# A change to a kernel

A Trainium2 kernel in Tile. Each change is traced through the code before it is run; then its result is given, and at the end why.

## The inputs

The reference program's inputs, by name, type and shape:

~~~text
L0_attn_u: float32 [2, 1024, 128]
L0_attn_W_in: float32 [772, 128]
L0_attn_conv_w: float32 [512, 4]
L0_attn_conv_b: float32 [512]
L0_attn_dt_bias: float32 [4]
L0_attn_A_log: float32 [4]
L0_attn_D: float32 [4]
L0_attn_norm_weight: float32 [256]
L0_attn_W_out: float32 [128, 256]
L0_ffn_w1: float32 [8, 128, 64]
L0_ffn_b1: float32 [8, 64]
L0_ffn_w2: float32 [8, 64, 128]
L0_ffn_b2: float32 [8, 128]
L0_ffn_centroids: float32 [8, 128]
L0_ffn_w_route: float32 [8, 128]
L1_attn_Wq: float32 [128, 128]
L1_attn_Wk: float32 [128, 128]
L1_attn_Wv: float32 [128, 128]
L1_attn_Wb: float32 [128]
L1_attn_ln_g: float32 [128]
L1_attn_ln_b: float32 [128]
L1_ffn_router_w: float32 [8, 128]
L1_ffn_experts_bias: float32 [8]
L1_ffn_w1: float32 [8, 128, 256]
L1_ffn_w3: float32 [8, 128, 256]
L1_ffn_w2: float32 [8, 256, 128]
L1_ffn_sw1: float32 [1, 128, 256]
L1_ffn_sw3: float32 [1, 128, 256]
L1_ffn_sw2: float32 [1, 256, 128]
L2_attn_ln_g: float32 [128]
L2_attn_ln_b: float32 [128]
L2_attn_w_qkv: float32 [128, 384]
L2_attn_b_qkv: float32 [384]
L2_attn_w_gate: float32 [128, 128]
L2_attn_b_gate: float32 [128]
L2_attn_w_proj: float32 [128, 128]
L2_attn_b_proj: float32 [128]
L2_ffn_norm1_w: float32 [128]
L2_ffn_Wq: float32 [128, 128]
L2_ffn_Wk: float32 [128, 32]
L2_ffn_Wv: float32 [128, 32]
L2_ffn_Wo: float32 [128, 128]
L2_ffn_norm2_w: float32 [128]
L2_ffn_router_w: float32 [128, 8]
L2_ffn_router_b: float32 [8]
L2_ffn_W1: float32 [8, 128, 512]
L2_ffn_b1: float32 [8, 512]
L2_ffn_W2: float32 [8, 128, 512]
L2_ffn_b2: float32 [8, 512]
L2_ffn_W3: float32 [8, 512, 128]
L2_ffn_b3: float32 [8, 128]
L3_attn_norm_w: float32 [128]
L3_attn_op_w: float32 [128, 128]
L3_attn_op_b: float32 [128]
L3_attn_f_in_w: float32 [514, 64]
L3_attn_f_conv_w: float32 [384, 4]
L3_attn_f_conv_b: float32 [384]
L3_attn_f_dt_bias: float32 [2]
L3_attn_f_A_log: float32 [2]
L3_attn_f_D: float32 [2]
L3_attn_f_gnorm_w: float32 [128]
L3_attn_f_outp_w: float32 [64, 128]
L3_attn_b_in_w: float32 [514, 64]
L3_attn_b_conv_w: float32 [384, 4]
L3_attn_b_conv_b: float32 [384]
L3_attn_b_dt_bias: float32 [2]
L3_attn_b_A_log: float32 [2]
L3_attn_b_D: float32 [2]
L3_attn_b_gnorm_w: float32 [128]
L3_attn_b_outp_w: float32 [64, 128]
L3_ffn_router_w: float32 [16, 128]
L3_ffn_router_bias: float32 [16]
L3_ffn_up_proj: float32 [16, 128, 64]
L3_ffn_gate_proj: float32 [16, 128, 64]
L3_ffn_down_proj: float32 [16, 64, 128]
L3_ffn_sh_gate: float32 [128, 128]
L3_ffn_sh_up: float32 [128, 128]
L3_ffn_sh_down: float32 [128, 128]
~~~

## The kernel

This version passes the check below. Parts that the changes do not touch are left out, as marked.

~~~python
from contextlib import ExitStack
import numpy as np
import concourse.bacc as bacc
import concourse.bass as bass
import concourse.tile as tile
from concourse import mybir
from concourse.bass_utils import run_bass_kernel_spmd
F32 = mybir.dt.float32
F32R = mybir.dt.float32r
I32 = mybir.dt.int32
AF = mybir.ActivationFunctionType
ALU = mybir.AluOpType
AX = mybir.AxisListType
PSUM = bass.MemoryType.PSUM
DRAM = bass.MemoryType.DRAM
P = 128
NB, SEQ = 2, 1024
T = NB * SEQ
NT = T // P
TPB = SEQ // P
G = 4
NG = NT // G
LATE = [b * NG // NB + n for n in range(NG // NB) for b in range(NB)]
# ... lines 24 to 29 left out
        self.parts, self.at, self.n = [], {}, 0
# ... lines 31 to 35 left out
        self.at[name] = (rows, self.n, dims)
# ... lines 37 to 42 left out
        self.t, self.at = t, pack.at
# ... lines 44 to 77 left out
def pack_l0(i):
# ... lines 79 to 91 left out
    k.add("wr", np.asarray(i["L0_ffn_w_route"]).T)
# ... lines 93 to 105 left out
def pack_l1(i):
# ... lines 107 to 112 left out
        same = row // (2 * b) == col // (2 * b)
# ... lines 114 to 120 left out
    k.add("wr", np.asarray(i["L1_ffn_router_w"]).T)
    k.add("br", rows_to_all(i["L1_ffn_experts_bias"]))
# ... lines 123 to 126 left out
def pack_l2(i):
# ... lines 128 to 136 left out
    half = P // 2
    theta = f(1.0) / f(10000.0) ** (np.arange(half, dtype=f) / f(half))
    ang = np.arange(SEQ, dtype=f)[:, None] * theta[None, :].astype(f)
    ang = ang.astype(f).reshape(TPB, P, half).transpose(1, 0, 2)
# ... lines 141 to 159 left out
    k.add("wr", i["L2_ffn_router_w"])
    k.add("br", rows_to_all(i["L2_ffn_router_b"]))
# ... lines 162 to 173 left out
def pack_l3(i):
# ... lines 175 to 190 left out
    k.add("wr", np.asarray(i["L3_ffn_router_w"]).T)
    k.add("br", rows_to_all(i["L3_ffn_router_bias"]))
# ... lines 193 to 213 left out
class Kern:
    def __init__(self, tc, c):
        self.tc, self.nc, self.c = tc, tc.nc, c
        self.turn = 0
        self.table, self.users = None, []
    def phase(self, name):
        table = self.nc.scalar.preload_act_table_set(name)
        for op in self.users or [self.table] * (self.table is not None):
            self.behind(table, op)
        self.table, self.users = table, []
    def act(self, out, in_, func, **kw):
        op = self.nc.scalar.activation(out, in_, func, **kw)
        if self.table is not None:
# ... lines 227 to 239 left out
    def copy(self, out, in_):
        self.turn += 1
        if self.turn % 2:
# ... lines 243 to 277 left out
    def normalise(self, pool, ps, x, xn, xT, xs=None, ms=None):
        for g in range(NG):
            mv, rs = self.moments(pool, lambda j: x[:, g * G + j, :], G, 1e-5, "ln")
            if ms is not None:
# ... lines 282 to 285 left out
            if xs is not None:
# ... lines 287 to 307 left out
    def top2(self, pool, lg, E):
# ... lines 309 to 311 left out
        cur, found = lg, []
# ... lines 313 to 327 left out
    def behind(self, op, first):
        self.tc.add_manual_dep(op.ins, first.ins.name, mybir.DependencyInfo(mybir.DependencyClass.NoSync, mybir.DependencyReason.SCHED_ONLY), reason="order")
# ... lines 330 to 341 left out
    def group_logits(self, ps, tag, lg, xT, g, w, bias, E):
        pl = ps.tile([P, G, E], F32, name="plg", tag=tag)
        for j in range(G):
            i = g * G + j
            self.mm(pl[:, j, :], xT[:, i * P : (i + 1) * P], w)
        self.nc.vector.tensor_add(grp(lg, g), pl, bias.unsqueeze(1).to_broadcast([P, G, E]))
    def logits(self, pool, ps, xT, w, bias, E):
# ... lines 349 to 351 left out
        lg = pool.tile([P, NT, E], F32, name="lg", tag="lg")
        self.nc.vector.tensor_add(lg, pl, bias.unsqueeze(1).to_broadcast([P, NT, E]))
        return lg
    def add_scaled(self, acc, i, out, w):
        self.nc.vector.scalar_tensor_tensor(acc[:, i, :], out, w, acc[:, i, :], ALU.mult, ALU.add)
class StateSpace:
    def __init__(self, K, pool, ps, parts):
        self.K, self.pool, self.ps, self.parts = K, pool, ps, parts
        for k, m in enumerate(parts):
            m["state"], m["halo"], m["front"], m["decay"], m["key"] = {}, {}, {}, {}, k
    def steps(self, dt):
        K, pool, ps, parts = self.K, self.pool, self.ps, self.parts
# ... lines 364 to 377 left out
        for k, m in enumerate(parts):
            na = m.get("rate")
            if na is None:
# ... lines 381 to 388 left out
    def stacked(self, units):
        K, ps = self.K, self.ps
# ... lines 391 to 393 left out
        for m, b, n in units:
# ... lines 395 to 397 left out
            l0 = (self.start(m, b, n) - b * TPB) * P
# ... lines 399 to 418 left out
    def front(self, units, busy=False):
        nc, K, ps = self.K.nc, self.K, self.ps
# ... lines 421 to 448 left out
        for (m, b, n), (_, xr, _, _, _) in zip(units, made):
            if n < TPB // G - 1:
# ... lines 451 to 461 left out
    def start(m, b, n):
        return b * TPB + (TPB // G - 1 - n if m["back"] else n) * G
    def decay(self, m, b, n, home, bufs, busy=False):
        K, ps = self.K, self.ps
# ... lines 466 to 472 left out
        bank = lambda name, shape=[P, W]: ps.tile(shape, F32, name=name, tag="ps")
# ... lines 474 to 493 left out
    def unit(self, m, b, n, busy=False):
        K, ps = self.K, self.ps
# ... lines 496 to 504 left out
        bank = lambda name, shape=[P, W]: ps.tile(shape, F32, name=name, tag="ps")
# ... lines 506 to 532 left out
        order = range(G - 1, -1, -1) if back else range(G)
        for a, j in enumerate(order):
            states.append((j, state))
            if n == TPB // G - 1 and a == G - 1:
# ... lines 537 to 540 left out
            for k in range(nx):
                if state is None:
                    nc.vector.tensor_copy(new[:, k, :], pst[:, k, :])
                    continue
                for h in range(2):
                    half = slice(64 * h, 64 * h + 64)
                    nc.vector.scalar_tensor_tensor(new[:, k, half], state[:, k, half], m["dec"][:, i0 + j, 2 * k + h : 2 * k + h + 1], pst[:, k, half], ALU.mult, ALU.add)
# ... lines 548 to 552 left out
        for k in range(nx):
            py = bank("py")
            for j in range(G):
                for h in range(2):
                    half = slice(64 * h, 64 * h + 64)
                    K.mm(py[half, j * P : (j + 1) * P], xdt[:, k, j, half], E[:, j, 2 * k + h, :])
            nc.vector.scalar_tensor_tensor(y[:, k, :], xs[:, k, :], m["D"][:, k : k + 1], py, ALU.mult, ALU.add)
            live = [(j, st) for j, st in states if st is not None]
# ... lines 561 to 582 left out
def together(*parts):
    live = list(parts)
    while live:
        live = [p for p in live if next(p, p) is not p]
def grp(a, g):
    return a[:, g * G : (g + 1) * G, :]
def layer0(K, x, xn, xT, w, e):
    nc, tc, c = K.nc, K.tc, K.c
    with ExitStack() as es:
        pa = es.enter_context(tc.tile_pool(name="a0", bufs=1))
        pf = es.enter_context(tc.tile_pool(name="f0", bufs=1))
        sa = es.enter_context(tc.tile_pool(name="sa0", bufs=5, space=PSUM))
        sf = es.enter_context(tc.tile_pool(name="sf0", bufs=3, space=PSUM))
        K.phase("sqrt_and_others")
        ms = pf.tile([P, NT], F32, name="ms")
        K.normalise(pf, sf, x, xn, xT, None, ms)
# ... lines 599 to 604 left out
        pcn = sf.tile([P, 8], F32, name="pcn", tag="ps")
        K.mm(pcn, cn, c["ident"][:8, :8])
        wr = pf.tile([P, 20], F32, name="wr")
        nc.vector.tensor_copy(wr[:, :8], pcn)
        nc.vector.tensor_copy(wr[:, 8:16], w["wr"])
        nc.vector.tensor_copy(wr[:, 16:], w["wdt"])
        pl = sf.tile([P, NT, 20], F32, name="pl", tag="ps")
        for i in range(NT):
            K.mm(pl[:, i, :], xT[:, i * P : (i + 1) * P], wr)
# ... lines 614 to 625 left out
        for n in range(TPB // G):
            space.front([(m, b, n) for b in range(NB)])
        K.phase("exp_and_others")
        space.steps(pl[:, :, 16:])
        together(*(space.decay(m, b, 0, pa, 2) for b in range(NB)))
# ... lines 631 to 634 left out
        lg = pf.tile(big, F32, name="lg")
        nc.vector.tensor_mul(lg, pl[:, :, :8], rn.unsqueeze(2).to_broadcast(big))
        nc.vector.tensor_add(lg, lg, pl[:, :, 8:16])
        m1, m2, _ = K.top2(pf, lg, 8)
        keep = pf.tile(big, F32, name="keep")
        gates = pf.tile(big, F32, name="gates")
        nc.vector.tensor_tensor(keep, lg, m2.unsqueeze(2).to_broadcast(big), ALU.is_ge)
        nc.vector.tensor_sub(gates, lg, m1.unsqueeze(2).to_broadcast(big))
# ... lines 643 to 659 left out
        def experts(g):
            pt = sf.tile([32, G, P], F32, name="pgt", tag="ps")
# ... lines 662 to 666 left out
            hT = []
            for k in range(4):
                ph = sf.tile([P, 512], F32, name="ph", tag="ps")
                K.mm(ph, e["w1"][:, k * P : (k + 1) * P], xT[:, g * 512 : (g + 1) * 512])
                hT.append(pf.tile([P, 512], F32, name="hT", bufs=6))
                K.act(hT[k], ph, AF.Gelu, bias=e["b1"][:, k : k + 1])
                pg = sf.tile([P, 512], F32, name="pg", tag="ps")
                K.mm(pg, spread[:, k * P : (k + 1) * P], gT.rearrange("p a b -> p (a b)"))
                nc.vector.tensor_mul(hT[k], hT[k], pg)
            po = sf.tile([P, G, P], F32, name="po", tag="ps")
            for j in range(G):
                for k in range(4):
                    K.mm(po[:, j, :], hT[k][:, j * P : (j + 1) * P], e["w2"][:, k, :], k == 0, False)
# ... lines 680 to 682 left out
        for n in range(TPB // G):
            if n:
                K.phase("exp_and_others")
                together(*(space.decay(m, b, n, pa, 2) for b in range(NB)))
                K.phase("gelu_and_others")
            together(*(space.unit(m, b, n) for b in range(NB)))
            for g in LATE[n * NB : n * NB + NB]:
# ... lines 690 to 695 left out
        K.table, K.users = None, []
def layer1(K, x, xn, xT, w, inp):
    nc, tc, c = K.nc, K.tc, K.c
    four = [P, G, P]
    with ExitStack() as es:
        pa = es.enter_context(tc.tile_pool(name="a1", bufs=1))
        pg = es.enter_context(tc.tile_pool(name="g1", bufs=1))
        pf = es.enter_context(tc.tile_pool(name="f1", bufs=1))
        sa = es.enter_context(tc.tile_pool(name="sa1", bufs=4, space=PSUM))
        sf = es.enter_context(tc.tile_pool(name="sf1", bufs=4, space=PSUM))
        K.normalise(pf, sf, x, xn, xT, inp["lists"][0])
        with tc.tile_pool(name="r1", bufs=1) as pr:
            m1, m2, hot = K.top2(pr, K.logits(pr, sf, xT, w["wr"], w["br"], 8), 8)
            d = Dispatch(K, pf, pr, sf, hot, 8, P, inp["lists"])
# ... lines 710 to 716 left out
        def block(n0):
# ... lines 718 to 729 left out
            pt = sf.tile([P, 2, P], F32, name="pxb", tag="ps")[:, :m, :]
# ... lines 731 to 734 left out
            pgt = sf.tile([P, 2, 2, P], F32, name="pgb", tag="ps")[:, :m]
            put = sf.tile([P, 2, 2, P], F32, name="pub", tag="ps")[:, :m]
# ... lines 737 to 744 left out
            po = sf.tile([P, 2, P], F32, name="pob", tag="ps")[:, :m, :]
# ... lines 746 to 758 left out
        def shared(g):
            rhs = xT[:, g * 512 : (g + 1) * 512]
            hT = pe.tile([P, 2, 512], F32, name="hT")
            for k in range(2):
                pgt = sf.tile([P, 512], F32, name="pgt", tag="ps")
                put = sf.tile([P, 512], F32, name="put", tag="ps")
# ... lines 765 to 768 left out
                nc.vector.tensor_mul(hT[:, k, :], sg, put)
            po = sf.tile(four, F32, name="po", tag="ps")
            for j in range(G):
                for k in range(2):
                    K.mm(po[:, j, :], hT[:, k, j * P : (j + 1) * P], t2[:, k, :], k == 0, k == 1)
# ... lines 774 to 866 left out
        S = [None] * NB
        def scan(t):
            for b in range(NB):
                i = b * TPB + t
# ... lines 871 to 881 left out
                if t < TPB - 1:
# ... lines 883 to 890 left out
        def close(g):
            mv, rs = K.moments(pg, lambda j: o[:, g * G + j, :], G, 1e-5, "lo", True)
            for j in range(G):
                i = g * G + j
                nc.vector.tensor_scalar(o[:, i, :], o[:, i, :], mv[:, j, 0:1], rs[:, j : j + 1], ALU.subtract, ALU.mult)
            nc.gpsimd.tensor_mul(grp(o, g), grp(o, g), w["g"].unsqueeze(1).to_broadcast(four))
            nc.gpsimd.tensor_add(grp(o, g), grp(o, g), w["b"].unsqueeze(1).to_broadcast(four))
        together(*(delta(g, b) for b, g in enumerate(LATE[:NB])))
        for n0 in range(0, d.n, 2):
            block(n0)
        for t in range(G):
            scan(t)
        together(*(delta(g, b) for b, g in enumerate(LATE[NB:])))
        for g in LATE[:NB]:
            close(g)
        for t in range(G, TPB):
            scan(t)
        for g in LATE[NB:]:
            close(g)
        for g in range(NG):
            shared(g)
        K.table, K.users = None, []
        for g in LATE:
            d.fetch(pe, acc, g, w12)
            K.act(grp(acc, g), grp(acc, g), AF.Silu)
            nc.vector.tensor_mul(grp(acc, g), grp(acc, g), grp(o, g))
            nc.vector.tensor_add(grp(x, g), grp(x, g), grp(acc, g))
def layer2(K, x, xn, xT, w, inp):
    nc, tc, c = K.nc, K.tc, K.c
    four = [P, G, P]
    flat = lambda a: a.rearrange("p a b -> p (a b)")
    with ExitStack() as es:
        keep = es.enter_context(tc.tile_pool(name="k2", bufs=1))
        s = keep.tile([P, NT, P], F32, name="s")
        h = keep.tile([P, NT, P], F32, name="h")
        hT = keep.tile([P, T], F32, name="hnT")
        rs = keep.tile([P, NT], F32, name="rs")
        lg = keep.tile([P, NT, 8], F32, name="lg")
        r2 = keep.tile([P, NT], F32, name="r2")
        normed = {}
        def norm(gs):
            for i in range(gs[0] * G, gs[-1] * G + G):
                K.sumsq(keep, rs[:, i : i + 1], h[:, i, :])
            at = slice(gs[0] * G, gs[-1] * G + G)
            K.powers(rs[:, at], rs[:, at], 1.0 / P, 1e-6)
            for g in gs:
                normed[g] = keep.tile(four, F32, name="hn", bufs=2)
                for j in range(G):
                    i = g * G + j
                    nc.vector.scalar_tensor_tensor(normed[g][:, j, :], h[:, i, :], rs[:, i : i + 1], w["n2"], ALU.mult, ALU.mult)
                nc.sync.dma_start(inp["lists"][0].rearrange("(i p) d -> p i d", p=P)[:, g * G : (g + 1) * G, :], normed[g])
        def hidden_columns(g, ps, tag):
            pt = ps.tile(four, F32, name="tp", tag=tag)
            for j in range(G):
                nc.tensor.transpose(pt[:, j, :], normed[g][:, j, :], c["ident"])
            K.copy(hT[:, g * G * P : (g + 1) * G * P], flat(pt))
        with ExitStack() as e1:
            pf = e1.enter_context(tc.tile_pool(name="f2", bufs=1))
            K.phase("sqrt_and_others")
            seqs = [Attention(K, pf, xn, w, h, b) for b in range(NB)]
            ms = keep.tile([P, NT], F32, name="ms")
            with tc.tile_pool(name="sn2", bufs=8, space=PSUM) as sn, tc.tile_pool(name="p2", bufs=1) as pp:
                n1 = w["n1"].rearrange("p (f two) -> p f two", two=2)
                turn = {}
                for n, a in (("cos", 0), ("sin", 0), ("cos", 1), ("sin", 1)):
                    turn[n, a] = pp.tile([P, TPB, 64], F32, name=f"{n}{a}")
                    nc.gpsimd.tensor_mul(turn[n, a], w[n], n1[:, :, a].unsqueeze(1).to_broadcast([P, TPB, 64]))
                K.normalise(pp, sn, x, xn, xT, None, ms)
                K.rsqrt(r2, ms, 1.0, 1e-5)
                for a in seqs:
                    a.prepare(pp, sn, ms, turn)
            for rate, log in inp["rates"]:
                nc.scalar.activation(rate, log, AF.Exp)
            pl = e1.enter_context(tc.tile_pool(name="l2", bufs=1))
            for a in seqs:
                a.loop = pl
            K.phase("natural_log_exp_and_others")
            with tc.manual_schedule(engines={mybir.EngineType.PE}):
                with ExitStack() as e3:
                    sm = e3.enter_context(tc.tile_pool(name="sm2", bufs=3, space=PSUM))
# ... lines 971 to 979 stand in the diff
        with ExitStack() as e2:
            pa = e2.enter_context(tc.tile_pool(name="a2", bufs=1))
# ... lines 982 to 991 stand in the diff
                w12 = K.pair_softmax(pf, K.lead(pf, m1, m2, d.last))
            pe = e2.enter_context(tc.tile_pool(name="e2", bufs=1))
            linear = linear_attention(K, pa, sa, xT, r2, w, s)
            turns = [0, 0, d.n // 2, d.n - 1]
            loaded = {}
            def load_rows(n):
                loaded[n] = pf.tile([P, 2, P], F32, name="xb", bufs=3)
                for r in range(2):
                    d.load(loaded[n][:, r, :], 2 * n + r)
            for n in range(d.n):
                for m in range(0 if n == 0 else n + 2, min(n + 3, d.n)):
                    load_rows(m)
                for _ in range(turns.count(n)):
                    next(linear)
                t = pf.tile([P, inp["rows"].shape[2]], F32, name="tw", bufs=3)
                d.weights(t, n, inp["rows"])
                xb = loaded.pop(n)
                pt = sf.tile([P, 2, P], F32, name="pxb", tag="ps")
                for r in range(2):
                    nc.tensor.transpose(pt[:, r, :], xb[:, r, :], c["ident"])
                xbT = pf.tile([P, 2 * P], F32, name="xbT", bufs=2)
                K.copy(xbT, flat(pt))
                hh = pe.tile([P, 4, 2 * P], F32, name="hh", bufs=2)
                for k0 in (0, 2):
                    p1 = sf.tile([P, 2, 2 * P], F32, name="p1", tag="ps")
                    p2 = sf.tile([P, 2, 2 * P], F32, name="p2", tag="ps")
                    for k in (k0, k0 + 1):
                        K.mm(p1[:, k - k0, :], t[:, k * P : (k + 1) * P], xbT)
                        K.mm(p2[:, k - k0, :], t[:, 512 + k * P : 512 + (k + 1) * P], xbT)
                        sg = pf.tile([P, 2 * P], F32, name="sg", bufs=3)
                        nc.scalar.activation(sg, p1[:, k - k0, :], AF.Silu, bias=t[:, 1536 + k : 1537 + k])
                        nc.vector.scalar_tensor_tensor(hh[:, k, :], p2[:, k - k0, :], t[:, 1540 + k : 1541 + k], sg, ALU.add, ALU.mult)
                po = sf.tile([P, 2, P], F32, name="po", tag="ps")
                for r in range(2):
                    for k in range(4):
                        K.mm(po[:, r, :], hh[:, k, r * P : (r + 1) * P], t[:, 1024 + k * P : 1024 + (k + 1) * P], k == 0, k == 3)
                yb = pf.tile([P, 2, P], F32, name="yb", bufs=3)
                nc.vector.tensor_add(yb, po, t[:, 1544:].unsqueeze(1).to_broadcast([P, 2, P]))
                for r in range(2):
                    d.store(yb[:, r, :], 2 * n + r)
            K.table, K.users = None, []
            for g in range(NG):
                d.fetch(pe, h, g, w12)
                K.act(grp(h, g), grp(h, g), AF.Silu)
                nc.vector.tensor_mul(grp(h, g), grp(h, g), grp(s, g))
                nc.vector.tensor_add(grp(x, g), grp(x, g), grp(h, g))
class Dispatch:
    def __init__(self, K, keep, pool, ps, chosen, E, R, lists, room=None):
        self.K, self.n, self.R, self.E = K, blocks_of(R, E), R, E
        self.xs, self.ys = lists
        self.out = []
        nc, tc, c = K.nc, K.tc, K.c
        big = [P, E, NT]
        flat = lambda a: a.rearrange("p a b -> p (a b)")
        turned = lambda a: a.rearrange("p e t -> p t e")
        tile = lambda n, shape, dt=F32: pool.tile(shape, dt, name="d" + n, tag="d" + n)
        less, ones, both = tile("lt", [P, P], F32R), tile("on", [P, P], F32R), tile("bo", big, F32R)
        nc.vector.tensor_scalar_mul(less, c["ge"], -1.0)
        nc.vector.tensor_copy(ones, c["ones"])
        nc.vector.tensor_add(turned(both), chosen[:, 0], chosen[:, 1])
        pr = ps.tile([P, 2, E, NT], F32, name="pr", tag="ps")
        K.mm(flat(pr[:, 0]), ones, flat(both))
        K.mm(flat(pr[:, 1]), less, flat(both))
        fresh = tile("fr", big)
        nc.gpsimd.memset(fresh, 1.0)
        nc.gpsimd.memset(fresh[:, :, 0], 0.0)
        cur = tile("cu", big)
        nc.vector.tensor_tensor_scan(flat(cur), flat(fresh), flat(pr[:, 0]), 0.0, ALU.mult, ALU.add)
        shape = [P, E, T // R]
        more = tile("mo", shape)
        marks = c["marks"].rearrange("p (a b) -> p a b", b=R // P)[:, :, 0]
        nc.vector.tensor_tensor(more, cur[:, :, NT - 1 :].to_broadcast(shape), marks.unsqueeze(1).to_broadcast(shape), ALU.is_gt)
        blocks, end, first = (tile(n, [P, E]) for n in ("bl", "en", "fi"))
        nc.vector.tensor_reduce(blocks, more, AX.X, ALU.add)
        nc.vector.tensor_tensor_scan(end, c["ones"][:, :E], blocks, 0.0, ALU.mult, ALU.add)
        nc.vector.tensor_sub(first, end, blocks)
        place = tile("pl", big)
        nc.vector.tensor_add(place, cur, pr[:, 1])
        nc.vector.scalar_tensor_tensor(place, first.unsqueeze(2).to_broadcast(big), float(R), place, ALU.mult, ALU.add)
        at, one = tile("at", [P, 2, NT]), tile("o", [P, 2, NT, E])
# ... lines 1072 to 1076 left out
        for n, (op, by) in (("hi", (ALU.logical_shift_right, 7)), ("lo", (ALU.bitwise_and, P - 1))):
# ... lines 1078 to 1083 left out
        (where, tag, bufs, most), (there, its, more) = room or ((pool, "dhh", 1, T), (pool, "dla", 2))
        assert 2 * NT * wide <= most
        hot = where.tile([P, 2 * NT, wide], F32R, name="dhh", tag=tag, bufs=bufs)
        pi = ps.tile([P, wide], F32, name="pinv", tag="ps")
        some = 4
        for a in range(0, 2 * NT, some):
            if a % NT == 0:
                half = slice(a, a + NT)
                shape = [P, NT, wide]
                h = hot[:, half]
                nc.vector.tensor_tensor(h, c["count"][:, :wide].unsqueeze(1).to_broadcast(shape), digits[0][:, half].unsqueeze(2).to_broadcast(shape), ALU.is_equal)
                nc.vector.tensor_mul(h, h.bitcast(F32), c["slot"][:, half].unsqueeze(2).to_broadcast(shape))
# ... lines 1096 to 1109 left out
        self.of = keep.tile([P, self.n], I32, name="dof")
# ... lines 1111 to 1124 left out
        slots = self.ys.rearrange("(k i p) d -> p k i d", k=2, p=P)
# ... lines 1126 to 1135 left out
def linear_attention(K, pa, sa, xT, r2, w, s):
# ... lines 1137 to 1146 left out
    for g in range(NG):
        first = g % (NG // NB) == 0
        kvs = nc.vector if g < NG // NB else nc.gpsimd
# ... lines 1150 to 1202 left out
                    nc.vector.tensor_add(new, sums, psum)
                sums = new
                state = pa.tile([P, 144], F32, name="state", tag="state", bufs=2)
                kvs.tensor_mul(state, sums, w["same"])
            nc.vector.tensor_scalar_add(nd[:, 128:], nd[:, 128:], 1e-5)
            nc.vector.reciprocal(nd[:, 128:], nd[:, 128:])
            nc.vector.tensor_mul(ao[:, j, :].rearrange("p (h m) -> p h m", m=8), nd[:, :128].rearrange("p (h m) -> p h m", m=8), nd[:, 128:].unsqueeze(2).to_broadcast([P, 16, 8]))
        pt = sa.tile(four, F32, name="pao", tag="ps")
        for j in range(G):
            nc.tensor.transpose(pt[:, j, :], ao[:, j, :], c["ident"])
        aT = two("aT", four)
        K.copy(aT, pt)
        pp = sa.tile(four, F32, name="pproj", tag="ps")
        for j in range(G):
            K.mm(pp[:, j, :], aT[:, j, :], w["wp"])
        nc.vector.tensor_add(grp(s, g), pp, w["bp"].unsqueeze(1).to_broadcast(four))
        yield
class Attention:
    def __init__(self, K, pf, xn, w, h, b):
        self.K, self.pf, self.xn, self.w, self.h, self.b = K, pf, xn, w, h, b
        self.mT, self.ao = {}, {}
    def parts(self, pp, dst, src, low):
        high = pp.tile([P, 512], F32R, name="high", tag="high", bufs=2)
        self.K.nc.scalar.copy(high, src)
        self.K.nc.vector.scalar_tensor_tensor(dst, high.bitcast(F32), low, src, ALU.mult, ALU.add)
    def prepare(self, pp, sc, ms, turn):
        K, pf, xn, w, b = self.K, self.pf, self.xn, self.w, self.b
        nc, c = K.nc, K.c
        four = [P, G, P]
        xrT = pp.tile([P, SEQ], F32, name="xrT", bufs=2)
        rs = pp.tile([P, TPB], F32, name="ars", bufs=2)
        for g in range(TPB // G):
            tiles = range(b * TPB + g * G, b * TPB + g * G + G)
            gr = rs[:, g * G : (g + 1) * G]
            K.rsqrt(gr, ms[:, tiles.start : tiles.stop], 1.0, 1e-6)
            xw = pp.tile(four, F32, name="xw", bufs=2)
            for j, i in enumerate(tiles):
                nc.scalar.activation(xw[:, j, :], xn[:, i, :], AF.Copy, scale=gr[:, j : j + 1])
            pair = xw.rearrange("p t (f two) -> p t f two", two=2)
            xe, xo = pair[:, :, :, 0], pair[:, :, :, 1]
            at = slice(g * G, g * G + G)
            cose, sine, coso, sino = (turn[n, a][:, at, :] for a in range(2) for n in ("cos", "sin"))
            xr = pp.tile(four, F32, name="xr", bufs=2)
            t2 = pp.tile([P, G, 64], F32, name="t2", bufs=2)
            t3 = pp.tile([P, G, 64], F32, name="t3", bufs=2)
            nc.gpsimd.tensor_mul(xr[:, :, :64], xe, cose)
            nc.gpsimd.tensor_mul(t2, xo, sino)
            nc.gpsimd.tensor_sub(xr[:, :, :64], xr[:, :, :64], t2)
            nc.gpsimd.tensor_mul(xr[:, :, 64:], xe, sine)
            nc.gpsimd.tensor_mul(t3, xo, coso)
            nc.gpsimd.tensor_add(xr[:, :, 64:], xr[:, :, 64:], t3)
            K.to_feature_major(sc, lambda i: xr[:, i % G, :], xrT, g)
        self.qT = qT = pf.tile([P, 4, SEQ], F32R, name="qT", bufs=2)
        self.kT = kT = pf.tile([P, SEQ], F32R, name="kT", bufs=2)
        self.va = va = pf.tile([P, TPB, 4, 32], F32, name="va", bufs=2)
        nc.gpsimd.memset(va, 0.0)
        nc.gpsimd.memset(va[:, :, :, 8], 1.0)
        for g in range(TPB // G):
            cols = slice(g * 512, (g + 1) * 512)
            pk = sc.tile([P, 512], F32, name="pk", tag="ps")
            K.mm(pk, w["wk"], xrT[:, cols])
            self.parts(pp, kT[:, cols], pk, w["klow"])
            for j in range(4):
                pq = sc.tile([P, 512], F32, name="pq", tag="ps")
                K.mm(pq, w["wq"][:, j, :], xrT[:, cols])
                self.parts(pp, qT[:, j, cols], pq, w["qlow"])
            pv = sc.tile([P, G, 32], F32, name="pv", tag="ps")
            for j in range(G):
                i = g * G + j
                K.mm(pv[:, j, :], xrT[:, i * P : (i + 1) * P], w["wv"])
            nc.vector.tensor_copy(va[:, g * G : (g + 1) * G, :, :8], pv.rearrange("p t (g d) -> p t g d", d=8))
    def banks(self, sb):
        out = [(sb * P, P, 0, 4, g, True) for g in range(4)]
        for a in range(0, sb * P, 512):
            m = min(512, sb * P - a)
            k = min(4, 1 << (512 // m).bit_length() - 1)
            out += [(a, m, j, k, g, False) for j in range(0, 4, k) for g in range(4)]
        return out
    def maxima(self, sb, shared, sm):
        K, pf, qT, kT = self.K, self.pf, self.qT, self.kT
# ... lines 1283 to 1292 stand in the diff
                tile.append(sm.tile([P, 512], F32, name="pm", tag="pm"))
                K.mm(tile[0], shared["ident"], shared["nge"], True, False)
            def scores():
                if not masked:
                    tile.append(sm.tile([P, 512], F32, name="pm", tag="pm"))
                rows = slice(32 * g, 32 * g + 32)
                for jj in range(k):
                    K.mm(tile[0][:, jj * m : (jj + 1) * m], qT[rows, j + jj, now], kT[rows, a : a + m], not masked, jj == k - 1 or not masked)
                    yield
                nc.vector.tensor_reduce(mx[:, starts.index(a), g, j : j + k], tile[0][:, : k * m].rearrange("p (j m) -> p j m", m=m), AX.X, ALU.max)
            return (mask if masked else None), scores
        def largest():
            top = mx[:, 0]
            for n in range(1, len(starts)):
                new = pf.tile([P, 4, 4], F32, name="top", bufs=2)
                nc.vector.tensor_max(new, top, mx[:, n])
                top = new
            top = top.rearrange("p g j -> p j g")
            m = mp.rearrange("p j (g r) -> p j g r", r=32)
            nc.vector.tensor_scalar_mul(m[:, :, :, 0], top, -1.0)
            nc.vector.scalar_tensor_tensor(m[:, :, :, 1], top, -1.0, m[:, :, :, 0].bitcast(F32), ALU.mult, ALU.subtract)
        def turn():
            pt = sm.tile(four, F32, name="pmt", tag="pm")
            for j in range(4):
                K.mm(pt[:, j, :], mp[:, j, :], shared["ident"])
            self.mT[sb] = pf.tile(four, F32R, name="mT", bufs=4)
            nc.scalar.copy(self.mT[sb], pt)
        return [bank(*b) for b in banks if b[-1]], [bank(*b) for b in banks if not b[-1]], largest, turn
    def weights(self, sb, tb, shared, sc):
        K, qT, kT = self.K, self.qT, self.kT
        scale = float(np.float32(1.0) / np.sqrt(np.float32(8.0)))
        now = slice(sb * P, (sb + 1) * P)
        pair = [P, 2, 4, P]
        psc = [sc.tile(pair, F32, name="psc", tag="ps") for _ in range(2)]
        bank = lambda g: psc[g // 2][:, g % 2]
        rows = lambda g: slice(32 * g, 32 * g + 32)
        if tb == sb:
            for g in range(4):
                K.mm(bank(g), shared["ident"], shared["nle"], True, False)
        yield
        for g in range(4):
            K.mm(bank(g), kT[rows(g), tb * P : (tb + 1) * P], qT[rows(g), :, now], tb < sb, False)
        for g in range(4):
            K.mm(bank(g), shared["ones"][rows(g), :], self.mT[sb][rows(g), :, :], False, True)
        self.pr = []
        for ps in psc:
            pr = self.loop.tile(pair, F32, name="pr", bufs=4)
            K.act(pr, ps, AF.Exp, scale=scale)
            self.pr += [pr[:, 0], pr[:, 1]]
    def values(self, sb, tb, prs, so):
        if tb == 0:
            self.po = so.tile([P, 4, P], F32, name="pat", tag="pat")
        for g, pr in enumerate(prs):
            self.K.mm(self.po[32 * g : 32 * g + 32], self.va[:, tb, g, :], pr, tb == 0, tb == sb)
        if tb == sb:
            self.ao[sb] = self.loop.tile([P, 4, P], F32, name="ao", bufs=3)
            self.K.copy(self.ao[sb], self.po)
    def close(self, sb, sm):
        K, pf, w = self.K, self.pf, self.w
        nc, c = K.nc, K.c
        i = self.b * TPB + sb
        at = pf.tile([P, P], F32, name="at", bufs=2)
        aT = pf.tile([P, P], F32, name="aT", bufs=2)
        def first():
            pt = sm.tile([P, G, P], F32, name="pat2", tag="pm")
            for j in range(4):
                nc.tensor.transpose(pt[:, j, :], self.ao[sb][:, j, :], c["ident"])
            hv = pt.rearrange("p j (g r) -> p g j r", r=32)
            rec = pf.tile([P, 4, 4], F32, name="rec", bufs=2)
            nc.vector.reciprocal(rec, hv[:, :, :, 8])
            nc.vector.tensor_mul(at.rearrange("p (g j d) -> p g j d", j=4, d=8), hv[:, :, :, :8], rec.unsqueeze(3).to_broadcast([P, 4, 4, 8]))
        def second():
            pt = sm.tile([P, P], F32, name="patT", tag="pm")
            nc.tensor.transpose(pt, at, c["ident"])
            nc.scalar.copy(aT, pt)
        def third():
            ph = sm.tile([P, P], F32, name="pho", tag="pm")
            K.mm(ph, aT, w["wo"])
            nc.vector.tensor_add(self.h[:, i, :], ph, self.xn[:, i, :])
        return first, second, third
def softmax_attention(K, pf, sm, sc, so, seqs, fill):
    nc, c = K.nc, K.c
    four = [P, G, P]
    shared = {n: pf.tile(s, F32R, name=n + "R") for n, s in (("ident", [P, P]), ("ones", [P, P]), ("nge", four), ("nle", four))}
    nc.vector.tensor_copy(shared["ident"], c["ident"])
    nc.vector.tensor_copy(shared["ones"], c["ones"])
    for n in ("nge", "nle"):
        nc.vector.tensor_copy(shared[n], seqs[0].w[n].unsqueeze(1).to_broadcast(four))
# ... lines 1381 to 1387 stand in the diff
    for n, (b, sb) in enumerate(tiles):
        plan.append(dict(zip(("masked", "plain", "largest", "turn"), seqs[b].maxima(sb, shared, sm))))
        plan[-1]["due"] = first[n] - (2 if n < 3 else 3)
    later = {}
    for s, part in fill:
        later.setdefault(s, []).append(part)
    def take(kind, s, most):
        want = left = 0
        for p in plan:
            left += len(p[kind])
            if left:
                want = max(want, -(-left // max(1, p["due"] - s + 1)))
        out = []
        while len(out) < min(want, most):
            p = next(p for p in plan if p[kind])
            out.append(p[kind].pop(0))
        for n, p in enumerate(plan):
            if p["largest"] and not p["masked"] and not p["plain"]:
                ready.append((n, p))
        return out
    ready = []
    def run(parts):
        for t in parts:
            if isinstance(t, dict):
                t["turn"]()
                t["turn"] = None
            else:
                t()
    def whole(units):
        for full, _ in units:
            if full:
                full()
    def rows(units):
        live = [r() for _, r in units]
        while live:
# ... lines 1423 to 1430 stand in the diff
        ready.clear()
    def phase(units):
        for a in range(0, len(units), 3):
            whole(units[a : a + 3])
            rows(units[a : a + 3])
    for s in range(-4, 0):
        run(later.pop(s, ()))
        phase(take("masked", s, 99))
        phase(take("plain", s, 99))
        finish(s)
    last = None
    for s, (b, sb, tb) in enumerate(steps):
        A = seqs[b]
        before = take("masked", s, 3)
        after = take("plain", s, 6)
        run(later.pop(s, ()))
        room = 3 - len(before)
        extra = after[3:]
        after = after[:3]
        before += extra[:room]
        after += extra[room:]
        whole(before)
        w = A.weights(sb, tb, shared, sc)
        next(w)
        rows(before)
        next(w, None)
        rows(after[:3])
        rows(after[3:])
        finish(s)
        if last:
            last()
        def last(A=A, s=s, sb=sb, tb=tb, prs=A.pr):
            A.values(sb, tb, prs, so)
            if tb == sb:
                for n, part in enumerate(A.close(sb, sm)):
                    later.setdefault(s + 3 + n, []).append(part)
    last()
    for s in sorted(later):
        run(later[s])
def layer3(K, x, xn, xT, w, inp, out):
    nc, tc, c = K.nc, K.tc, K.c
    four = [P, G, P]
    with ExitStack() as es:
        pa = es.enter_context(tc.tile_pool(name="a3", bufs=1))
        pf = es.enter_context(tc.tile_pool(name="f3", bufs=1))
        sa = es.enter_context(tc.tile_pool(name="sa3", bufs=4, space=PSUM))
        sf = es.enter_context(tc.tile_pool(name="sf3", bufs=3, space=PSUM))
        K.phase("sqrt_and_others")
        t3 = tc.tile_pool(name="t3", bufs=1)
        tmp = t3.__enter__()
        w3 = inp["load"](tmp)
        X = [pa.tile([P, NB, SEQ + 2], F32, name=f"X{d}") for d in "fb"]
        nc.gpsimd.memset(X[0][:, :, :3], 0.0)
        nc.gpsimd.memset(X[1][:, :, SEQ - 1 :], 0.0)
        wst = []
        for n, dr in enumerate("fb"):
            wst.append(pa.tile([P, 2, 384], F32, name=dr + "wst"))
            nc.gpsimd.tensor_mul(wst[n], w3[dr + "cw"], w3[dr + "wx"].unsqueeze(1).to_broadcast([P, 2, 384]))
            nc.vector.tensor_scalar_mul(wst[n], wst[n], w3[dr + "n"])
        wz = pa.tile([P, P], F32, name="wzn")
        nc.vector.tensor_scalar_mul(wz, w["wz"], w["nw"])
        wr = pa.tile([P, 20], F32, name="wrn")
        nc.vector.tensor_copy(wr[:, :16], w["wr"])
        nc.vector.tensor_scalar_mul(wr[:, 16:], w["wdt"], w["nw"])
        rs = pa.tile([P, NT], F32, name="ars")
        pl = sf.tile([P, NT, 20], F32, name="plg", tag="ps")
        for g in range(NG):
            mv, r = K.moments(pf, lambda j: x[:, g * G + j, :], G, 1e-5, "ln")
            for j in range(G):
                i = g * G + j
                nc.vector.tensor_scalar(xn[:, i, :], x[:, i, :], mv[:, j, 0:1], r[:, j : j + 1], ALU.subtract, ALU.mult)
            gr = rs[:, g * G : (g + 1) * G]
            K.mean_squares(gr, mv, r)
            K.rsqrt(gr, gr, 1.0, 1e-5)
            xw = tmp.tile([P, G, 192], F32, name="xw", bufs=2)
            for j in range(G):
                i = g * G + j
                nc.scalar.activation(xw[:, j, :P], xn[:, i, :], AF.Copy, scale=rs[:, i : i + 1])
            nc.gpsimd.tensor_copy(xw[:, :, P:], xw[:, :, :64])
            K.to_feature_major(sf, lambda i: xn[:, i, :], xT, g)
            b, l0 = g * G // TPB, g * G % TPB * P
# ... lines 1512 to 1525 left out
            for i in range(g * G, g * G + G):
                K.mm(pl[:, i, :], xT[:, i * P : (i + 1) * P], wr)
        t3.__exit__(None, None, None)
        we = inp["experts"](pf)
        with tc.tile_pool(name="r3", bufs=1) as pr:
            lg = pr.tile([P, NT, 16], F32, name="lg")
            nc.vector.tensor_add(lg, pl[:, :, :16], w["br"].unsqueeze(1).to_broadcast([P, NT, 16]))
            m1, m2, hot = K.top2(pr, lg, 16)
# ... lines 1534 to 1540 left out
        s0 = xn
        for g in range(NG):
            nc.gpsimd.tensor_add(grp(s0, g), grp(xn, g), w["opb"].unsqueeze(1).to_broadcast(four))
        def gated(i, po, r):
            nc.vector.scalar_tensor_tensor(s0[:, i, :], po, r, s0[:, i, :], ALU.mult, ALU.add)
# ... lines 1546 to 1554 left out
        pairs = [[(m, b, n) for m in parts] for b in range(NB) for n in range(TPB // G)]
# ... lines 1556 to 1566 left out
        for g in range(NG):
            pt = sf.tile([16, G, P], F32, name="pgt", tag="ps")
            for j in range(G):
                nc.tensor.transpose(pt[:, j, :], weights[:, g * G + j, :], c["ident"])
            gT = pf.tile([P, 512], F32, name="hT", bufs=4)[:16]
# ... lines 1572 to 1578 left out
        def experts(g):
# ... lines 1580 to 1586 left out
            po = sf.tile([P, 512], F32, name="psh", tag="po", bufs=1)
            for k in range(9):
                wg, wu, wd = (we["gate"][:, k, :], we["up"][:, k, :], we["down"][:, k, :]) if k < 8 else (w["sg"], w["su"], w["sd"])
                pgt = sf.tile([P, 512], F32, name="pgt", tag="ps")
                put = sf.tile([P, 512], F32, name="put", tag="ps")
                K.mm(pgt, wg, rhs)
                K.mm(put, wu, rhs)
                hT = pf.tile([P, 512], F32, name="hT", bufs=4)
                K.act(hT, pgt, AF.Silu)
                nc.vector.tensor_mul(hT, hT, put)
                if k < 8:
                    nc.gpsimd.tensor_mul(hT, hT, gb[k // 2][:, k % 2, :])
                K.mm(po, wd, hT, k == 0, k == 8)
# ... lines 1600 to 1603 left out
        for g in range(NG):
            together(experts(g))
        for g in range(NG):
            pt = sf.tile(four, F32, name="pacc", tag="ps")
# ... lines 1608 to 1610 left out
            nc.vector.tensor_mul(grp(s0, g), grp(s0, g), pt)
            nc.vector.tensor_add(grp(x, g), grp(x, g), grp(s0, g))
            nc.sync.dma_start(out[:, g * G : (g + 1) * G, :], grp(x, g))
def build(tc, io, packs):
    nc = tc.nc
    with ExitStack() as ctx:
# ... lines 1617 to 1619 left out
        for g in range(NG):
# ... lines 1621 to 1623 left out
        def load(into, n, by=nc.scalar):
# ... lines 1625 to 1627 left out
        K = Kern(tc, load(pool, "c"))
# ... lines 1629 to 1632 left out
        with tc.tile_pool(name="const0", bufs=1) as pool0:
# ... lines 1634 to 1639 left out
        with tc.tile_pool(name="const2", bufs=1) as pool0:
# ... lines 1641 to 1645 left out
def kernel(**inputs):
# ... lines 1647 to 1655 left out
    io["out"] = nc.dram_tensor("out", (NB, SEQ, P), F32, kind="ExternalOutput").ap()
# ... lines 1657 to 1660 left out
~~~

## The check

Each version is built for the chip and then run in the instruction-level simulator with its race detector on. The run must end, and the outputs must be finite and agree with the reference within bounds. A version can fail by a data race, a semaphore race, a deadlock, NaN or inf, wrong values, a read of memory that it has not written, or a refusal by the build. The simulator fills memory that was never written with NaN and refuses most reads of bytes that still belong to an earlier tile. Tile gives a tile its slot at its first write; tiles of one tag take their slots in the order in which the code first writes them, while other ready work may be reordered; a deadlock over slots is found when the kernel is built.

## Change 1, to the kernel above

~~~diff
--- before.py
+++ after.py
@@ -971,9 +971,9 @@
                     sc = e3.enter_context(tc.tile_pool(name="sc2", bufs=2, space=PSUM))
                     so = e3.enter_context(tc.tile_pool(name="so2", bufs=1, space=PSUM))
                     half = TPB * (TPB + 1) // 2
-                    mid = half + G * (G + 1) // 2
-                    routed = [(half + 6, lambda: norm([0, 1])), (mid + 6, lambda: norm([2]))]
-                    for g, s0 in ((0, half + 9), (1, half + 11), (2, mid + 9)):
+                    mid = TPB * (TPB + 1) - G * (G + 1) // 2
+                    routed = [(half + 6, lambda: norm([0, 1])), (mid + 6, lambda: norm([3]))]
+                    for g, s0 in ((0, half + 9), (1, half + 11), (3, mid + 9)):
                         routed.append((s0, lambda g=g: hidden_columns(g, sm, "pm")))
                         routed.append((s0 + 3, lambda g=g: K.group_logits(sm, "pm", lg, hT, g, w["wr"], w["br"], 8)))
                     softmax_attention(K, pf, sm, sc, so, seqs, routed)
@@ -982,10 +982,10 @@
             pf = e2.enter_context(tc.tile_pool(name="m2", bufs=1))
             sa = e2.enter_context(tc.tile_pool(name="sa2", bufs=3, space=PSUM))
             sf = e2.enter_context(tc.tile_pool(name="sf2", bufs=5, space=PSUM))
-            norm([NG - 1])
+            norm([2])
             K.table, K.users = None, []
-            hidden_columns(NG - 1, sf, "ps")
-            K.group_logits(sf, "ps", lg, hT, NG - 1, w["wr"], w["br"], 8)
+            hidden_columns(2, sf, "ps")
+            K.group_logits(sf, "ps", lg, hT, 2, w["wr"], w["br"], 8)
             with tc.tile_pool(name="r2", bufs=1) as pr:
                 m1, m2, hot = K.top2(pr, lg, 8)
                 d = Dispatch(K, pf, pr, sf, hot, 8, 2 * P, inp["lists"])
@@ -1283,10 +1283,10 @@
         nc = K.nc
         four = [P, G, P]
         now = slice(sb * P, (sb + 1) * P)
-        mp = shared["mp"][(self.b * TPB + sb) % 4]
+        mp = shared["mp"][shared["order"].index((self.b, sb)) % 4]
         banks = self.banks(sb)
         starts = sorted({a for a, *_ in banks})
-        mx = pf.tile([P, len(starts), 4, 4], F32, name=f"mx{len(starts)}", bufs=3)
+        mx = pf.tile([P, len(starts), 4, 4], F32, name=f"mx{len(starts)}", bufs=4)
         def bank(a, m, j, k, g, masked):
             tile = []
             def mask():
@@ -1381,7 +1381,7 @@
     shared["mp"] = [pf.tile(four, F32R, name=f"mp{n}") for n in range(4)]
     for t in shared["mp"]:
         nc.vector.memset(t.bitcast(F32), 0.0)
-    tiles = [(b, sb) for b in range(NB) for sb in range(TPB)]
+    tiles = shared["order"] = [(b, TPB - 1 - n if b else n) for b in range(NB) for n in range(TPB)]
     steps = [(b, sb, tb) for b, sb in tiles for tb in range(sb + 1)]
     first = [steps.index((b, sb, 0)) for b, sb in tiles]
     plan = []
@@ -1423,8 +1423,7 @@
             live = [r for r in live if next(r, r) is not r]
     def finish(s):
         for n, p in ready:
-            if p["largest"]:
-                assert n < 4 or plan[n - 4]["turn"] is None
+            if p["largest"] and (n < 4 or plan[n - 4]["turn"] is None):
                 p["largest"]()
                 p["largest"] = None
                 later.setdefault(max(s + 1, first[n] - 1), []).append(p)
~~~

### Trace

1. The diff by hunk.
- Hunk 1: `mid` goes from 36+10=46 to 72−10=62. The in-loop `norm`, `hidden_columns` and `group_logits` move from group 2 to group 3, at steps 68, 71 and 74. It touches tags `hn` (bufs=2) and `pm` (bufs=3), and `h`, `rs`, `hT`, `lg`.
- Hunk 2: the group handled after the loop becomes 2.
- Hunk 3: `mp` is chosen by position in `shared["order"]`; tags `mx1`, `mx2`, `mx3` get bufs 4.
- Hunk 4: batch 1 runs sb = 7 down to 0.
- Hunk 5: the assert in `finish` becomes a condition, and `ready.clear()` stays.

2. Positions. first = 0,1,3,6,10,15,21,28 for batch 0, then 36,44,51,57,62,66,69,71 for sb = 7..0. `due` = −2,−1,1,3,7,12,18,25,33,41,48,54,59,63,66,68. `shared["order"]` is set before `maxima` is called, and the index equals n, so `mp` stays n % 4.

3. Is `h` written before `norm([3])`? Group 3 is tiles 12..15, which are batch 1, sb 4..7. The last of them is sb=4, with diagonal step 57+4=61. Its `last` runs in trip 62 with s=61 and queues close parts at 64, 65, 66. `third` writes `h[:, 12, :]` at 66, ahead of 68. Groups 0 and 1 finish at 35+5=40, ahead of 42.

Steps end at 71. Keys 72..76 run in the final `sorted(later)` loop, key 74 among them, after `hidden_columns(3)` at 71. sb=0 closes at 74..76, before `norm([2])` in `e2`.

4. Tag `hn`: the first writes are g=0,1 (step 42), 3 (step 68), 2 (after the loop). Tile 3 takes the slot of tile 0, last read at step 45. Tile 2 takes that of tile 1, read at 47. Both readers precede the new writers.

5. Bank counts from `banks`: 4 masked per tile. Plain per sb:
- sb1: m=128, k=4, 4 banks.
- sb2: k=2, 8.
- sb3 and sb4: 16.
- sb5: 20; sb6: 24; sb7: 32.

New plain order for n=8..15: 32,24,20,16,16,8,4,0.

6. Can a deferred `largest` be lost? `take` appends (n, p) again on every call while `p["largest"]` stands and both lists are empty. A skipped entry therefore returns at the next step, and duplicates are stopped by `p["largest"] = None`.

7. Masked schedule: `want` is the largest ceil(left/(due−s+1)).
- s=−4: 8/4 gives 2, and likewise through s=−1, which finishes tiles 0 and 1.
- s=0,1: tile 2. s=2,3: tile 3.
- From s=4 one bank goes per step, since any remainder gives ceil ≥ 1. At s=4 the last tile needs 48/65, which is 1.
- Tile n ≥ 4 has its masked banks at steps 4n−12..4n−9: tile 8 at 20–23, tile 12 at 36–39, 13 at 40–43, 14 at 44–47, 15 at 48–51.

From tile 8 on, masked work runs far ahead of `due`.

8. Tags of `mx`. `len(starts)` is 1 for sb=0, 2 for sb 1..4, and 3 for sb 5..7. The first write is the `tensor_reduce` of the first masked bank, and the last read is in `largest`.
- `mx1`: n=0,15.
- `mx3`: n=5,6,7,8,9,10, first written at steps 8,12,16,20,24,28.
- `mx2`: n=1,2,3,4,11,12,13,14.

With four slots, tile 9 needs tile 5 released before step 24, and tile 10 needs tile 6 released before step 28. Tile 11 (step 32) through tile 14 (step 44) need tiles 1..4 released.

9. When does `largest` run? This needs the plain schedule, capped at 6 per step. Cumulative plain counts through tiles 1..7 are 4,12,28,44,64,88,120, and through tile 8, 152.
- s=−4: 28/8 gives 4, 44/12 gives 4, 64/17 gives 4, 88/23 gives 4, 120/30 gives 4, 152/38 gives 4, 176/46 gives 4.
- At 4 per step, 4(s+5) banks are taken by the end of step s, which is one step ahead of the due 3 (28 by s=2) and exactly on pace for the dues 25 (120) and 33 (152).
- Tile 5 finishes at s=11 and tile 6 at s=17.
- Tile 5 needs plan[1] turned (step 0), so its `largest` runs at 11, ahead of 24. Tile 6 needs plan[2] turned (step 2) and runs at 17, ahead of 28.
- Tile 4 finishes at s=7, when its masked banks end.

Every `mx` slot is freed earlier in program order than its next writer. With three slots tile 8 (step 20) would need tile 5 only, while tile 10 (28) would need tile 7 (25), so four gives more margin.

10. Batch 1 turns. After s=33, the remainders are 24 by 41, 44 by 48, 60 by 54, 76 by 59, 84 by 63 and 88 by 66.
- s=34: 24/8=3, 44/15 gives 3, 60/21 gives 3, 76/26 gives 3. The rate is 3.
- Tile 9 ends at 41, tile 10 at 48, tile 11 at 53, and tile 12 (76) at step 59.
- After 26 steps at 3, 78 are taken. At s=60 six of tile 13 remain over 4 steps, giving 2; 10/7 also gives 2. Tile 13 ends at about 62 and tile 14 by 66.
- Turns are at first−1: 35,43,50,56,61,65,68,70.
- Tile 15 has no plain banks and is ready at step 51, but plan[11] turns at 56. This is where the old assert would fire. `run(later.pop(56))` turns tile 11, and `finish(56)` then runs `largest` of tile 15, writing `mp[3]` after `turn` has read it. Its own turn is at 70, before `weights` at 71.
- Tiles 12, 13 and 14 need plans 8, 9 and 10 turned (35, 43, 50), which they are by 59, 62 and 66. Each `largest` is at or before `due`, so each turn lands at first−1.

11. Tag `mT` (bufs=4), and `self.mT[sb]` kept per Attention object. Turns come in order n. Tile n's `mT` is read until step first[n+1]−1. Tile 15 turns at 70 and needs tile 11's slot, last read at 61. Tile 12 at 61 needs tile 8's, read until 43. All readers lie earlier on PE.

12. Tag `ao` (bufs=3). The write for diagonal step s is in trip s+1, and the read by `first` is at s+3. The last diagonals are 65, 68, 70, 71. The writes fall in trips 66, 69, 71 and after the loop, and the reads at 68, 71, 73, 74. The final write needs the slot of diagonal 65, read at 68. `at` and `aT` (bufs=2): key 73 writes `at` for sb1 and needs sb3's, read at 69. Key 74 writes it for sb0 and needs sb2's, read at key 72. `aT` for sb0 at 75 needs sb2's, read at 73. No cycle forms.

13. Tag `pm` (3 banks). Parts in `run` write and consume their tile before `whole(before)`, and at most 3 masked tiles are open at once. With one masked bank per step, `room` is 2, and at rate ≤4 `extra` has at most 1. `rows` then holds at most 3 tiles on distinct banks. Space growth is one slot per `mx` tag, 64+128+192 = 384 bytes per partition; the total cannot be formed from the printed lines.

14. Values: `weights` and `values` depend on (sb, tb) only, and tb still ascends from 0. `pat` is restarted with `tb == 0` for each tile. `lg`, `hT` and the `lists` rows are written for groups 0, 1, 3, 2, so all four are covered before `top2`.

15. No fault was found. The riskiest access is the write of `mp[3]` by tile 15, closed by `plan[n - 4]["turn"] is None` together with the re-append in `take`. The remaining risk is SBUF space from the extra `mx` slots. The forecast is a pass.

Verdict before the run: it passes the check (chance of passing: 85 in 100).

### Result

The version passed the check.

## Why change 1 passed

A near version deadlocked:

~~~text
DeadlockException: Deadlock detected!
Tile mx2_4546 (needed by I-6668, InstTensorReduce from kernel.py::1302) is waiting for a slot of tag 'mx2' (without tag= or offset=, a tile's tag is its name) of pool 'f2' (bufs=3); all of that tag's slots are held by mx2_4543, mx2_4544, mx2_4545.
Tile pm_6768 (needed by I-6769, InstMatmult from kernel.py::247) is waiting for a slot of tag 'pm' (without tag= or offset=, a tile's tag is its name) of pool 'sm2' (bufs=3); all of that tag's slots are held by pm_6660, pm_6704, pm_6747.
If the tiles on a line above must be live at the same time, raise bufs= for their tag or give some of them another tag.
[cut]
~~~

From that version to this one:

~~~diff
--- before.py
+++ after.py
@@ -1287,5 +1287,5 @@
         banks = self.banks(sb)
         starts = sorted({a for a, *_ in banks})
-        mx = pf.tile([P, len(starts), 4, 4], F32, name=f"mx{len(starts)}", bufs=3)
+        mx = pf.tile([P, len(starts), 4, 4], F32, name=f"mx{len(starts)}", bufs=4)
         def bank(a, m, j, k, g, masked):
             tile = []
~~~

The tight place is tag `mx2`. `len(starts)` is 2 for sb 1..4, so in the reversed order positions 11..14 (batch 1, sb 4..1) share it. From step 4 `take("masked", s, 3)` yields one bank per step, so these tiles are first written by `tensor_reduce` at steps 32, 36, 40 and 44. Position 11 is last read in `largest`, which waits for its 16 plain banks (steps 48–53). All four tiles are live from 44 to 53, and `bufs=4` is exactly enough.

The rule comes from the message: tiles of a tag that must be live together need that many slots. The schedule comes from the code.

With `bufs=3`, the reduce I-6668 waits to write `mx2_4546` while `mx2_4543`..`mx2_4545` hold the slots; these are likely positions 14 and 11..13. Likely its `pm` bank stays unread, the three `pm` slots fill, and matmul I-6769 stalls ahead of position 11's plain banks. That deadlock is found at build and gives no program.

In the kernel before the change, the order sb 1..4 likely protected `bufs=3`: position 9 is freed by its `largest` at step 27, and position 12 is first written, by a plain bank, at 33.

The pass is a simulator result; the chip was not run.

The trace in hindsight. Steps 8 and 9 decided it: with four slots, tiles 11..14 take the slots of tiles 1..4, all freed by step 7.

Step 8, "The first write is the `tensor_reduce` of the first masked bank", is false for tiles 1..6. Their plain banks write `mx` first, at steps −4, −3, −1, 3, 7 and 12, so tile 5 is first written at 7, not 8. No slot count changes.

Step 9, "so four gives more margin", is false: it tested only `mx3`. `mx2` needs all four slots, since tile 14 is written at 44 and tile 11 is freed at 53.

Step 10, "78 are taken" and "six of tile 13 remain", is false: steps 58 and 59 take 2 each, so 76 are taken and eight remain. Tile 13 ends at 63, not 62; its turn stays at 65.

Step 13 could not total the space because lines are left out; the build settles that it fits.

To carry over. When a change reorders the tiles of a statically scheduled loop, list for each pool tag (here each `mx{len(starts)}`) the step of every tile's first write and last read, and compare the largest number live at once with `bufs`.
